# A change to a kernel

A Trainium2 kernel in raw Bass. Each change is traced through the code before it is run; then its result is given, and at the end why.

## The inputs

From the reference program:

~~~python
kernel_name = 'mk_prb_d1_jaxref_r4_5f0852'
~~~

The reference program's inputs, by name, type and shape:

~~~text
L0_attn_x: float32 [4, 512, 1024]
L0_attn_Wq: float32 [1024, 1024]
L0_attn_bq: float32 [1024]
L0_attn_Wk: float32 [1024, 1024]
L0_attn_bk: float32 [1024]
L0_attn_Wv: float32 [1024, 1024]
L0_attn_bv: float32 [1024]
L0_attn_Wo: float32 [1024, 1024]
L0_attn_bo: float32 [1024]
L0_ffn_gate_q: int32 [3584, 1024]
L0_ffn_gate_s: float32 [3584, 8]
L0_ffn_up_q: int32 [3584, 1024]
L0_ffn_up_s: float32 [3584, 8]
L0_ffn_down_q: int32 [1024, 3584]
L0_ffn_down_s: float32 [1024, 28]
~~~

## The kernel

This version passes the check below. Parts that the changes do not touch are left out, as marked.

~~~python
from contextlib import ExitStack
import numpy as np
import concourse.bass as bass
from concourse import mybir
F32 = mybir.dt.float32
F16 = mybir.dt.float16
I32 = mybir.dt.int32
ALU = mybir.AluOpType
ACT = mybir.ActivationFunctionType
AX_X = mybir.AxisListType.X
P = 128
HI, LO = 0, 1
BANK = 512
def build(nc, x_in, Wq, bq, Wk, bk, Wv, bv, Wo, bo, gate_q, gate_s, up_q, up_s, down_q, down_s, out):
    B, S, H = x_in.shape
    T = B * S
    KT = H // P
    DH = 32
    NH = H // DH
    TG = P // DH
    GROUPS = P // TG
    INTER = gate_q.shape[0]
    NI = INTER // P
    TT = T // P
    HALF = T // 2
    CHUNK = T // 4
    CT = CHUNK // P
    EPS = 1e-5
    THRESH = 0.001
    INV_SQRT_D = float(np.float32(1.0 / np.sqrt(DH)))
    W_SCALE = 64.0
    ROWS = 8
    W_UNSCALE = 1.0 / W_SCALE
# ... lines 34 to 36 left out
    ctx_dram = nc.dram_tensor("ctx_scratch", [TT, P, TG, 2, KT, GROUPS], F16).ap()
    xt_dram = nc.dram_tensor("xt_scratch", [TT, P, 2, KT, P], F16).ap()
    with ExitStack() as whole:
        def sem(name):
            return whole.enter_context(nc.semaphore(name))
        def sb(stack, name, shape, dt):
            return stack.enter_context(nc.sbuf_tensor(name, shape, dt))
# ... lines 44 to 46 left out
        psum = whole.enter_context(nc.psum_tensor("banks", [P, 8, BANK], F32))
        with ExitStack() as st:
            wt = sb(st, "wt", [P, 3, 2, KT, H], F16)
            bias_qkv = sb(st, "bias_qkv", [P, 3, H], F32)
            x_tile = sb(st, "x_tile", [P, H], F32)
# ... lines 52 to 57 left out
            with ExitStack() as s1:
                w_rows = sb(s1, "w_rows", [P, ROWS, H], F32)
            with ExitStack() as s2:
                turned = sb(s2, "turned", [P, 3, P * NH], F16)
                probs_t = sb(s2, "probs_t", [P, GROUPS * P], F16)
                stacks = sb(s2, "stacks", [P, 3, NH, 4 * DH], F16)
                s_c = sb(s2, "s_c", [P, GROUPS, DH], F32)
                p_c = sb(s2, "p_c", [P, GROUPS, DH], F32)
                p_stack = sb(s2, "p_stack", [P, GROUPS, 4, DH], F16)
                ctx_parts = sb(s2, "ctx_parts", [P, TG, 2, KT, GROUPS], F16)
        LOWER = 74 * 1024
        lower = sb(whole, "lower", [P, LOWER // 4], F32)
# ... lines 70 to 74 left out
        def carve(*wanted):
            at, views = 0, []
            for shape, dt in wanted:
                n = int(np.prod(shape))
                words = n // 2 if dt == F16 else n
                view = lower[:, at:at + words]
                view = view if dt == F32 else view.bitcast(dt)
                names = "abcde"[:len(shape)]
                views.append(view.rearrange(f"p ({' '.join(names)}) -> p {' '.join(names)}",
                                            **dict(zip(names[1:], shape[1:]))))
                at += words
            assert at * 4 <= LOWER
            return views
        wo_rows, ctx_a, wo_t, ctx_b = carve(((2, H), F32), ((CT * TG, 2, KT, GROUPS), F16),
                                            ((2, KT, H), F16), ((CT * TG, 2, KT, GROUPS), F16))
        ctx_t = (ctx_a, ctx_b)
        q_raw, q_16, gu_t, down_t, g_acc, u_acc, h_sb, h_parts, down_tmp = carve(
# ... lines 92 to 96 left out
        const_ready = sem("const_ready")
        w_loaded = [sem(f"w_loaded{k}") for k in range(ROWS)]
        w_turned = sem("w_turned")
        w_hi = sem("w_hi")
        w_lo = sem("w_lo")
        bias_loaded = [sem(f"bias_loaded{k}") for k in range(4)]
        bias_turned = sem("bias_turned")
# ... lines 104 to 154 left out
        h_hi = sem("h_hi")
        h_lo = sem("h_lo")
        down_done = sem("down_done")
        down_copied = sem("down_copied")
        down_added = sem("down_added")
        tail_done = sem("tail_done")
        tail_added = sem("tail_added")
        res_loaded = [sem(f"res_loaded{k}") for k in range(4)]
        y_stored = sem("y_stored")
        anchors = sem("anchors")
        def anchor(eng):
            eng.sem_inc(anchors, 1)
        block = whole.enter_context(nc.Block())
        GATE, UP, DOWN = 0, 1, 2
        Q, K, V = 0, 1, 2
        STEPS = [["S0"], ["S1"], ["S2"], ["S3"], ["X"], ["T4"], ["T5"], [], ["T6"], [], ["T7"], [], [], ["R0"],
                 ["R1"], ["R2"], ["R3", "V0"], ["V1"], [], ["V2"], ["V3"], [], [], []]
        QUARTERS = len(STEPS)
        STATS_AT, ROOT_AT, NORM_AT, SHIFT_AT, EXP_AT, MASK_AT, DIVIDE_AT, P_AT = 0, 2, 2, 3, 5, 7, 7, 8
        LAST_UNITS = (QUARTERS - 2) // 2
        def walk(eng, first, body):
            first()
            body(1)
            with eng.Fori(2, TT - 1) as i:
                body(i)
            body(TT - 1)
            body(TT)
        BATCH_AT = {17: 0, 19: 1, 21: 2, 23: 3}
        BIAS_AT = {10: 0, 13: 1, 15: 2}
        STATS_1, ROOT_1, NORM_1, X_1 = 10, 11, 12, 13
        def opening(weights, first_x, quarter, second_x):
            first_x()
            for w in range(ROWS):
                weights(w)
            for w in range(ROWS, 3 * KT):
                weights(w)
                quarter(w - ROWS)
                second_x(w)
            for s in range(3 * KT - ROWS, 3 * KT):
                quarter(s)
        def steps_of(i, s):
            for name in STEPS[s]:
                kind, n = name[0], int(name[1:] or 0)
                if kind == "X":
                    if not isinstance(i, int) or i + 1 < TT:
                        yield kind, n
                elif kind == "R":
                    if projects(i):
                        yield kind, n
                else:
                    yield kind, n
        def wo_half(part, n2):
            n, k = n2 // 2, 4 * (n2 % 2)
            return wo_t[:, part, k:k + 4, n * P:(n + 1) * P]
        def wo_bank():
            return psum[:, 1, :].rearrange("p (k r) -> p k r", r=P)
        def output_bank(n):
            return n % 2 if n > KT else 0
        def projects(i):
            return not (isinstance(i, int) and i == TT)
        def wait_pos(eng, s, value):
            if not isinstance(value, int) or value > 0:
                eng.wait_ge(s, value)
        BATCH_BANK = 2
        def pair(n):
            return psum[:, 4 + 2 * n:6 + 2 * n, :].rearrange("p b c -> p (b c)")
        bias_rows = s_c[:].rearrange("p g d -> p (g d)")
        def rows_landed(w):
            return sum(16 if n < 2 * KT else 16 * TG for n in range(w % ROWS, w + 1, ROWS))
        def weight_pair(w):
            n = (4, 6, 2)[w % 3]
            return psum[:, n:n + 2, :].rearrange("p b c -> p (b c)")
        def batch_bank(m):
            return psum[:, BATCH_BANK + m % 2, :].bitcast(F16)
        def s_pair(k):
            return k % 2
        def v_pair(k):
            return (k + 1) % 2
        def block_of(k, r):
            src = pair(v_pair(k)).rearrange("p (g r a b) -> p r b a g", r=TG, a=KT, b=TG)
            return src[r * DH:(r + 1) * DH, r, :, :, :]
        def context_block(k, r, part):
            return ctx_parts[r * DH:(r + 1) * DH, :, part, :, 8 * k:8 * k + 8]
        def unit_view(u):
            return unit32[:, u % 2, :].rearrange("p (h d) -> p h d", d=DH)
        def stack_view(u, part):
            mat, x0 = u // 2, (u % 2) * (NH // 2)
            places = ((0, 1) if part == HI else (2, 3)) if mat == 0 else ((0, 2) if part == HI else (1, 3))
            return [stacks[:, mat, x0:x0 + NH // 2, n * DH:(n + 1) * DH] for n in places]
        k_turns = turned[:, K, :].rearrange("p (x t) -> p x t", t=P)
        def batch_matrix(m):
            return Q if m < 4 else V
        def batch_dest(eng, j, m):
            if batch_matrix(m) == Q:
                wait_pos(eng, s_done, j * 4)
            else:
                wait_pos(eng, pv_done, j * 4)
            return turned[:, batch_matrix(m), :].rearrange("p (t x) -> p t x", x=NH)\
                [:, :, 8 * (m % 4):8 * (m % 4) + 8]
        def batch_source(m):
            return batch_bank(m).rearrange("p (x t) -> p t x", t=P)
        FIRST_DOWN = 16
        EARLY = 16 - FIRST_DOWN // 2
        def downs(t, idx):
            if idx % 2:
                return
            if idx >= FIRST_DOWN and has_prev(t):
                yield 1, (idx - FIRST_DOWN) // 2
            if idx < FIRST_DOWN and not (isinstance(t, int) and t < 2):
                yield 2, EARLY + idx // 2
        def by_dve(d):
            return d % 8 in (0, 2)
        def slow_rank(d):
            return sum(not by_dve(e) for e in range(d))
        SLOTS = []
        for unit in range(32):
# ... lines 271 to 273 left out
        GU_SLOT = {unit: n for n, (kind, unit) in enumerate(SLOTS) if kind == "gu"}
        DOWN_SLOT = {unit: n for n, (kind, unit) in enumerate(SLOTS) if kind == "down"}
        def in_use(t, slot):
            kind, unit = SLOTS[slot]
            return kind == "gu" or not isinstance(t, int) or t >= 2 or (t == 1 and unit >= FIRST_DOWN)
        def is_first(slot):
            kind, unit = SLOTS[slot]
            return kind == "gu" and unit // 2 % 8 == 0
        def units_made(t, slot):
            before = (0, 32)[t] if isinstance(t, int) and t < 2 else 36 * t - 6
            return before + sum(in_use(t, n) for n in range(slot + 1))
        def adds_made(t, slot):
            before = (0, 28)[t] if isinstance(t, int) and t < 2 else 32 * t - 6
            return before + sum(in_use(t, n) and not is_first(n) for n in range(slot + 1))
        def has_prev(t):
            return not (isinstance(t, int) and t == 0)
        def has_next(t):
            return not (isinstance(t, int) and t == NI - 1)
        OUT = -1
        LEAD = 11
        TAIL = [(NI - 2, d) for d in range(EARLY, 16)] + [(NI - 1, d) for d in range(LEAD)]
# ... lines 295 to 297 left out
        def by_pool(item):
            return item[1] % 3 == 1 if item[0] == OUT else item[1] in (1, 3, 6, 9, 11, 14)
        TAIL_FROM = 12 * (NI - 2) + 6
        TAIL_POOL = [item for item in TAIL if by_pool(item)]
        TAIL_FAST = [item for item in TAIL if not by_pool(item)]
        def made_by(items, half):
            return 1 + max(n for n, (t, d) in enumerate(items) if t == NI - 1 and d // 8 == half)
        CONV_GATE, CONV_DOWN, CONV_UP = 9, 25, 29
        HI_AT0, HI_AT1 = 3, 13
        SILU_AT = {19: 0, 27: 1}
        POOL_AT = {0: ("h", 0), 4: ("l", 0), 7: ("h", 1), 18: ("l", 1)}
        def gu_pair(n):
            return psum[:, 2 * n:2 * n + 2, :].rearrange("p b c -> p (b c)")
        def turned_weights(mat, t):
            if mat == DOWN:
                return down_t[:, :, :, :].rearrange("p a k o -> p (a k o)")[:, bass.ds((t % 2) * KT * P, KT * P)]
            return gu_t[:, mat, :, :].rearrange("p k o -> p (k o)")
        h_flat = h_parts.rearrange("p a b c d -> p (a b c d)")
        def h_part(t, half, part):
            return h_flat[:, bass.ds((t % 2) * (4 * HALF) + (half * 2 + part) * HALF, HALF)]
        def tiles(eng, body):
            body(0)
            body(1)
            with eng.Fori(2, NI - 1) as t:
                body(t)
            body(NI - 1)
        @block.tensor
        def _(pe):
            mm, turn = nc.tensor.matmul, nc.tensor.transpose
            pe.wait_ge(const_ready, 2)
            def weights(w):
                pe.wait_ge(w_loaded[w % ROWS], rows_landed(w))
                wait_pos(pe, w_hi, w - 2)
                wait_pos(pe, w_lo, w - 2)
                for k in range(KT):
                    last = turn(weight_pair(w)[:, k * P:(k + 1) * P], w_rows[:, w % ROWS, k * P:(k + 1) * P],
                                ident32[:])
                last.then_inc(w_turned, 1)
            def project(i, s):
                u, ks = s // 4, range(2 * (s % 4), 2 * (s % 4) + 2)
                if s == 0:
                    pe.wait_ge(x_turned, i * 16 + 16)
                if s % 4 == 0:
                    wait_pos(pe, unit_copied, i * 6 + (u - 1))
                for k in ks:
                    for n, (wp, xp) in enumerate(((HI, HI), (LO, HI), (HI, LO))):
                        at = (i % 2) * (2 * KT * P) + (xp * KT + k) * P
                        last = mm(psum[:, u % 2, :], xt_tile[:, :, :].rearrange("p a b -> p (a b)")[:, bass.ds(at, P)],
                                  wt[:, u // 2, wp, k, (u % 2) * BANK:(u % 2 + 1) * BANK],
                                  start=(k == 0 and n == 0), stop=(k == KT - 1 and n == 2))
                if s % 4 == 3:
                    last.then_inc(unit_done, 1)
            def batch(j, m):
                mat = batch_matrix(m)
                if m % 4 == 0:
                    pe.wait_ge(unit_lo, j * 6 + (2 * mat + 2))
                wait_pos(pe, batch_out[m % 2], j * 4 + m // 2)
                for n in range(8):
                    last = turn(batch_bank(m)[:, n * P:(n + 1) * P], stacks[:, mat, 8 * (m % 4) + n, :], ident16[:])
                last.then_inc(batch_done, 1)
            def scores(j, k):
                if k == 0:
                    pe.wait_ge(batch_out[0], j * 4 + 2)
                    pe.wait_ge(batch_out[1], j * 4 + 2)
                    pe.wait_ge(k_turned, j * 16 + 16)
                    wait_pos(pe, ctx_lo, j * 4)
                elif k >= 2:
                    pe.wait_ge(s_out, j * 4 + (k - 1))
                for n in range(8):
                    at = (8 * k + n) * P
                    last = mm(pair(s_pair(k))[:, n * P:(n + 1) * P], turned[:, Q, at:at + P],
                              k_turns[:, :, TG * (8 * k + n):TG * (8 * k + n + 1)], start=True, stop=True)
                last.then_inc(s_done, 1)
            def head_products(j, k):
                if k == 0:
                    pe.wait_ge(batch_out[0], j * 4 + 4)
                    pe.wait_ge(batch_out[1], j * 4 + 4)
                    pe.wait_ge(s_out, j * 4 + 4)
                elif k >= 2:
                    pe.wait_ge(ctx_lo, j * 4 + (k - 1))
                pe.wait_ge(p_turned[k], j * 16 + 16)
                for n in range(8):
                    at = (8 * k + n) * P
                    last = mm(pair(v_pair(k))[:, n * P:(n + 1) * P], turned[:, V, at:at + P],
                              probs_t[:, at:at + P], start=True, stop=True)
                last.then_inc(pv_done, 1)
            def first_quarter(s):
                pe.wait_ge(w_hi, 4 * (s // 4) + 4)
                pe.wait_ge(w_lo, 4 * (s // 4) + 4)
                project(0, s)
                if s in BATCH_AT:
                    pe.wait_ge(w_hi, 3 * KT)
                    pe.wait_ge(w_lo, 3 * KT)
                    batch(0, BATCH_AT[s])
            def turn_wo(n2):
                n, half = n2 // 2, n2 % 2
                pe.wait_ge(wo_loaded[n % 2], 16 * (n // 2 + 1))
                if n2 == 0:
                    pe.wait_ge(unit_copied, TT * 6)
                else:
                    pe.wait_ge(wo_hi, n2)
                    pe.wait_ge(wo_lo, n2)
                for k in range(4):
                    last = turn(psum[:, 1, k * P:(k + 1) * P],
                                wo_rows[:, n % 2, (4 * half + k) * P:(4 * half + k + 1) * P], ident32[:])
                last.then_inc(wo_turned, 1)
            def output_unit(n, ks):
                c, ho = n // KT, n % KT
                if ks[0] == 0:
                    if n < KT:
                        pe.wait_ge(wo_hi, 2 * n + 2)
                        pe.wait_ge(wo_lo, 2 * n + 2)
                    if ho == 0:
                        pe.wait_ge(ctx_loaded[c % 2], 16 * (c // 2 + 1))
                    if n and n != KT + 1:
                        pe.wait_ge(proj_out, n if n <= KT else n - 1)
                for k in ks:
                    for m, (wp, cp) in enumerate(((HI, HI), (HI, LO), (LO, HI))):
                        last = mm(psum[:, output_bank(n), :], wo_t[:, wp, k, ho * P:(ho + 1) * P],
                                  ctx_t[c % 2][:, :, cp, k, :], start=(k == 0 and m == 0),
# ... lines 418 to 438 left out
            def first_tile():
                opening(weights, lambda: None, first_quarter, lambda w: None)
# ... lines 441 to 443 left out
            def pair_free(t, slot):
                tile_of, before = (t, slot - 3) if slot >= 3 else (t - 1, slot + 33)
                if slot < 3 and not has_prev(t):
                    return
                if not in_use(tile_of, before):
                    before -= 3
                if is_first(before):
                    unit = SLOTS[before][1]
                    pe.wait_ge(gu_first, tile_of * 4 + (2 * (unit // 16) + unit % 2 + 1))
                else:
                    pe.wait_ge(gu_added, adds_made(tile_of, before))
            def gate_up(t, idx):
                mat, g, half = idx // 16, idx // 2 % 8, idx % 2
                slot = GU_SLOT[idx]
                if idx in (0, 16):
                    pe.wait_ge(q_ready[mat], 16 * t + 16)
                pair_free(t, slot)
                for c in range(2):
                    for part in (HI, LO):
                        last = mm(psum[:, 2 * (slot % 3) + c, :], gu_t[:, mat, g, :],
                                  xt[:, (2 * half + c) * CT:(2 * half + c + 1) * CT, part, g, :],
                                  start=(part == HI), stop=(part == LO))
                last.then_inc(gu_done, 1)
            def down_fast(t, back, idx, d):
                slot = DOWN_SLOT[idx]
                down_operands(t - back, d)
                pair_free(t, slot)
                down_half(2 * (slot % 3), t - back, d, 0)
                down_half(2 * (slot % 3) + 1, t - back, d, 1).then_inc(gu_done, 1)
            def down_operands(t, d):
                if d == 0:
                    pe.wait_ge(q_ready[DOWN], 16 * t + 16)
                if d % 8 == 0:
                    pe.wait_ge(h_lo, t * 2 + (d // 8 + 1))
            def down_half(bank, t, d, c):
                half, ho = d // 8, d % 8
                weights = down_t[:, :, :, :].rearrange("p a k o -> p (a k o)")
                for part in (HI, LO):
                    at = (t % 2) * (4 * HALF) + ((half * 2 + part) * HALF + c * BANK)
                    last = mm(psum[:, bank, :], weights[:, bass.ds((t % 2) * (KT * P) + ho * P, P)],
                              h_flat[:, bass.ds(at, BANK)], start=(part == HI), stop=(part == LO))
                return last
            def down(t, d, n):
                down_operands(t, d)
                for c in range(2):
                    wait_pos(pe, down_copied, 2 * n + (c - 1))
                    down_half(6 + c, t, d, c).then_inc(down_done, 1)
# ... lines 491 to 493 left out
            def tile(t):
                for idx in range(32):
                    gate_up(t, idx)
                    for back, d in downs(t, idx):
                        if by_dve(d):
                            down_fast(t, back, idx, d)
                        else:
                            down(t - back, d, 12 * (t - back) + slow_rank(d))
# ... lines 502 to 504 left out
            def turn_out(u, pair_at, done, halves):
                for k in range(KT):
                    last = turn(psum[:, pair_at + k // 4, (k % 4) * P:(k % 4 + 1) * P],
                                acc[:, u // 8, k, (u % 8) * P:(u % 8 + 1) * P], ident32[:])
                    if k == KT - 1 or (halves and k == KT // 2 - 1):
                        last.then_inc(done, 1)
            for t, d in TAIL:
                pool_n = TAIL_FROM + slow
                if t == OUT and d % 8 == 0:
                    pe.wait_ge(down_added, 2 + TAIL_FROM + made_by(TAIL_POOL, d // 8))
                    pe.wait_ge(tail_added, made_by(TAIL_FAST, d // 8))
                if by_pool((t, d)):
                    if t == OUT:
                        pe.wait_ge(down_copied, 2 * pool_n)
                        turn_out(d, 6, down_done, True)
                    else:
                        down(t, d, pool_n)
                    slow += 1
                else:
                    if fast < 3:
                        pe.wait_ge(gu_added, adds_made(NI - 1, 33 + fast))
                    else:
                        pe.wait_ge(tail_added, fast - 2)
                    if t == OUT:
                        turn_out(d, 2 * (fast % 3), tail_done, False)
                    else:
                        down_operands(t, d)
                        down_half(2 * (fast % 3), t, d, 0)
                        down_half(2 * (fast % 3) + 1, t, d, 1).then_inc(tail_done, 1)
                    fast += 1
        @block.scalar
        def _(act):
            run = nc.scalar.activation
            def weights(w):
                act.wait_ge(w_turned, w + 1)
                run(wt[:, w // KT, HI, :, (w % KT) * P:(w % KT + 1) * P],
                    weight_pair(w).rearrange("p (k r) -> p k r", r=P), ACT.Copy,
                    scale=W_SCALE).then_inc(w_hi, 1)
            def root(i):
                act.wait_ge(ln_var, i + 1)
                run(ln_small[:, 3:4], ln_small[:, 2:3], ACT.Sqrt).then_inc(ln_std, 1)
            def x_part(i):
                act.wait_ge(xn_ready, i + 1)
                wait_pos(act, x_turned, i * 16)
                run(x_parts[:, HI, :], x_tile[:], ACT.Copy).then_inc(x_hi, 1)
            def unit_part(i, u):
                act.wait_ge(unit_copied, i * 6 + (u + 1))
                if u // 2 == K:
                    wait_pos(act, k_turned, i * 16)
                elif not isinstance(i, int) or i:
                    act.wait_ge(batch_done, i * 8 + (2 * (u // 2) - 4))
                dst, src = stack_view(u, HI), unit_view(u)
                for n in range(2):
                    last = run(dst[n], src, ACT.Copy)
                last.then_inc(unit_hi, 1)
            def batch_copy(j, m):
                act.wait_ge(batch_done, j * 8 + (m + 1))
                dst = batch_dest(act, j, m)
                run(dst, batch_source(m), ACT.Copy).then_inc(batch_out[0], 1)
            def scores_out(j, k):
                act.wait_ge(s_done, j * 4 + (k + 1))
                if k == 0:
                    wait_pos(act, mask_done, j)
                src = pair(s_pair(k)).rearrange("p (g h r) -> p g r h", r=TG, h=NH)
                for r in range(TG):
                    last = run(s_c[r * DH:(r + 1) * DH, 8 * k:8 * k + 8, :],
                               src[r * DH:(r + 1) * DH, :, r, :], ACT.Copy, scale=INV_SQRT_D)
                last.then_inc(s_out, 1)
            def exponentials(j):
                act.wait_ge(shifted, j + 1)
                run(p_c[:], p_c[:], ACT.Exp).then_inc(exp_done, 1)
            def prob_hi(j, q):
                if q == 0:
                    act.wait_ge(norm_done, j + 1)
                wait_pos(act, p_turned[q], j * 16)
                for n in range(2):
                    last = run(p_stack[:, 8 * q:8 * q + 8, n, :], p_c[:, 8 * q:8 * q + 8, :], ACT.Copy)
                last.then_inc(p_hi, 1)
            def head_products_hi(j, k):
                act.wait_ge(pv_done, j * 4 + (k + 1))
                if k == 0:
                    wait_pos(act, ctx_stored, j * 64)
                for r in range(TG):
                    last = run(context_block(k, r, HI), block_of(k, r), ACT.Copy)
                last.then_inc(ctx_hi, 1)
            def wo_part(n2):
                act.wait_ge(wo_turned, n2 + 1)
                if n2 == 0:
                    act.wait_ge(bias_loaded[3], 16)
                    act.wait_ge(unit_done, 6 * TT)
                run(wo_half(HI, n2), wo_bank(), ACT.Copy, scale=W_SCALE).then_inc(wo_hi, 1)
            def output_out(n):
                c, ho = n // KT, n % KT
                act.wait_ge(proj_done, n + 1)
                run(acc[:, c // 2, ho, (c % 2) * CHUNK:(c % 2 + 1) * CHUNK]
                    .rearrange("p (t g r) -> p t g r", g=GROUPS, r=TG),
                    psum[:, output_bank(n), :].rearrange("p (t r g) -> p t g r", r=TG, g=GROUPS), ACT.Identity,
                    bias=bias_o[:, ho:ho + 1], scale=W_UNSCALE).then_inc(proj_out, 1)
            def tile_2(i):
                for s in range(QUARTERS):
# ... lines 605 to 630 left out
            def first_quarter(s):
                if s % 4 == 0 and s:
                    unit_part(0, s // 4 - 1)
                if BATCH_AT.get(s, 1) % 2 == 0:
                    batch_copy(0, BATCH_AT[s])
                if s == QUARTERS - 1:
                    unit_part(0, 5)
            def second_x(w):
                if w == ROOT_1:
                    root(1)
                if w == X_1:
                    x_part(1)
            def first_tile():
                opening(weights, lambda: x_part(0), first_quarter, second_x)
            walk(act, first_tile, tile_2)
            def conv(mat, t):
                act.wait_ge(q_loaded[mat], t * 16 + 16)
                wait_pos(act, q_ready[mat], 16 * t)
                run(q_16[:, mat, :], q_raw[:, mat, :], ACT.Copy).then_inc(q_conv[mat], 1)
            act.wait_ge(xt_stored, 16 * TT)
            act.wait_ge(ctx_lo, TT * 4)
# ... lines 652 to 657 left out
            def first_group(t, mat, half):
                acc_of, scale = (g_acc, gate_scale) if mat == GATE else (u_acc, up_scale)
                act.wait_ge(gu_done, units_made(t, GU_SLOT[16 * mat + half]))
                if mat == UP:
                    wait_pos(act, h_done, t * 2 + (half - 1))
                else:
                    wait_pos(act, silu_done, t * 2 + (half - 1))
                anchor(act)
                run(acc_of[:, half, :], gu_pair(GU_SLOT[16 * mat + half] % 3), ACT.Copy,
                    scale=scale[:, :, :].rearrange("p t k -> p (t k)")[:, bass.ds(t * KT, 1)]).then_inc(gu_first, 1)
            def silu(t, half):
                act.wait_ge(gu_added, adds_made(t, GU_SLOT[14 + half]))
                wait_pos(act, h_lo, t * 2 + (half - 1))
                wait_pos(act, h_hi, t * 2 + (half - 1))
                run(h_sb[:, half, :], g_acc[:, half, :], ACT.Silu).then_inc(silu_done, 1)
            def hidden_hi(t, half):
                act.wait_ge(h_done, t * 2 + (half + 1))
                run(h_part(t, half, HI), h_sb[:, half, :], ACT.Copy).then_inc(h_hi, 1)
            def down_copy(t, d, n):
                scale = 1.0
                if not (isinstance(t, int) and t == OUT):
                    scale = down_scale[:, :, :].rearrange("p h t -> p (h t)")[:, bass.ds(t + (d % 8) * NI, 1)]
                act.wait_ge(down_added, n + 1)
                buffer = (n if isinstance(n, int) else slow_rank(d)) % 2
                for c in range(2):
                    act.wait_ge(down_done, 2 * n + (c + 1))
                    anchor(act)
                    run(down_tmp[:, buffer, c * BANK:(c + 1) * BANK], psum[:, 6 + c, :], ACT.Copy, scale=scale)\
                        .then_inc(down_copied, 1)
            def tile(t):
# ... lines 688 to 703 left out
            tiles(act, tile)
            for n, (t, d) in enumerate(TAIL_POOL):
                if n in (1, 3):
                    hidden_hi(NI - 1, n // 2)
                down_copy(t, d, TAIL_FROM + n)
        @block.vector
        def _(dve):
            v = nc.vector
            def layer_stats(i):
                dve.wait_ge(x_loaded, i * 16 + 16)
                for c in range(2):
                    v.bn_stats(stats[:, c, :], x_tile[:, c * 512:(c + 1) * 512]).then_inc(ln_stats, 1)
                dve.wait_ge(ln_stats, i * 2 + 2)
                anchor(dve)
                v.bn_aggr(ln_small[:, 0:2], stats[:, :, :]).then_inc(ln_mv, 1)
                dve.wait_ge(ln_mv, i + 1)
                v.tensor_scalar(ln_small[:, 2:3], ln_small[:, 1:2], EPS, None, ALU.add).then_inc(ln_var, 1)
            def layer_norm(i):
                dve.wait_ge(ln_std, i + 1)
                v.reciprocal(ln_small[:, 4:5], ln_small[:, 3:4]).then_inc(ln_rstd, 1)
                dve.wait_ge(ln_rstd, i + 1)
                v.tensor_scalar(x_tile[:], x_tile[:], ln_small[:, 0:1], ln_small[:, 4:5],
                                ALU.subtract, ALU.mult).then_inc(xn_ready, 1)
            def x_part(i):
                dve.wait_ge(x_hi, i + 1)
                v.tensor_tensor(x_parts[:, LO, :], x_tile[:], x_parts[:, HI, :], ALU.subtract).then_inc(x_lo, 1)
            def weights(w):
                at = slice((w % KT) * P, (w % KT + 1) * P)
                dve.wait_ge(w_hi, w + 1)
                v.scalar_tensor_tensor(out=wt[:, w // KT, LO, :, at],
                                       in0=weight_pair(w).rearrange("p (k r) -> p k r", r=P), scalar=W_SCALE,
                                       in1=wt[:, w // KT, HI, :, at], op0=ALU.mult,
                                       op1=ALU.subtract).then_inc(w_lo, 1)
            def unit_copy(i, u):
                dve.wait_ge(unit_done, i * 6 + (u + 1))
                wait_pos(dve, unit_lo, i * 6 + (u - 1))
                v.scalar_tensor_tensor(out=unit32[:, u % 2, :], in0=psum[:, u % 2, :], scalar=W_UNSCALE,
                                       in1=bias_qkv[:, u // 2, (u % 2) * BANK:(u % 2 + 1) * BANK],
                                       op0=ALU.mult, op1=ALU.add).then_inc(unit_copied, 1)
            def batch_copy(j, m):
                dve.wait_ge(batch_done, j * 8 + (m + 1))
                dst = batch_dest(dve, j, m)
                v.tensor_copy(dst, batch_source(m)).then_inc(batch_out[1], 1)
            def over_heads(ap):
                return ap.rearrange("p (g a) -> p g a", a=1).broadcast_to((P, GROUPS, DH))
            def softmax_shift(j):
                dve.wait_ge(s_out, j * 4 + 4)
                v.tensor_reduce(sums[:, 0, :], s_c[:], AX_X, ALU.max).then_inc(row_max, 1)
                dve.wait_ge(row_max, j + 1)
                wait_pos(dve, p_lo, j * 4)
                v.tensor_tensor(p_c[:], s_c[:], over_heads(sums[:, 0, :]), ALU.subtract).then_inc(shifted, 1)
            def softmax_mask(j):
                dve.wait_ge(exp_done, j + 1)
                v.scalar_tensor_tensor(out=p_c[:], in0=s_c[:], scalar=THRESH, in1=p_c[:],
                                       op0=ALU.is_gt, op1=ALU.mult).then_inc(mask_done, 1)
                dve.wait_ge(mask_done, j + 1)
                v.tensor_reduce(sums[:, 1, :], p_c[:], AX_X, ALU.add).then_inc(sum_done, 1)
            def softmax_divide(j):
                dve.wait_ge(sum_done, j + 1)
                v.reciprocal(sums[:, 2, :], sums[:, 1, :]).then_inc(recip_done, 1)
                dve.wait_ge(recip_done, j + 1)
                v.tensor_tensor(p_c[:], p_c[:], over_heads(sums[:, 2, :]), ALU.mult).then_inc(norm_done, 1)
            def head_products_lo(j, k):
                dve.wait_ge(ctx_hi, j * 4 + (k + 1))
                for r in range(TG):
                    last = v.tensor_tensor(context_block(k, r, LO), block_of(k, r), context_block(k, r, HI),
                                           ALU.subtract)
                last.then_inc(ctx_lo, 1)
            def wo_part(n2):
                dve.wait_ge(wo_hi, n2 + 1)
                v.scalar_tensor_tensor(out=wo_half(LO, n2), in0=wo_bank(), scalar=W_SCALE, in1=wo_half(HI, n2),
                                       op0=ALU.mult, op1=ALU.subtract).then_inc(wo_lo, 1)
            def tile_2(i):
                more = not isinstance(i, int) or i + 1 < TT
# ... lines 778 to 803 left out
            def first_quarter(s):
                if s in (4, 12):
                    dve.wait_ge(bias_loaded[s // 8], 16)
                if s == 20:
                    dve.wait_ge(bias_turned, 1)
                if s % 4 == 0 and s:
                    unit_copy(0, s // 4 - 1)
                if s == QUARTERS - 1:
                    unit_copy(0, 5)
                if BATCH_AT.get(s, 0) % 2:
                    batch_copy(0, BATCH_AT[s])
            def second_x(w):
                if w == STATS_1:
                    layer_stats(1)
                if w == NORM_1:
                    layer_norm(1)
                if w == X_1:
                    x_part(1)
            def first_tile():
                opening(weights, lambda: x_part(0), first_quarter, second_x)
            walk(dve, first_tile, tile_2)
            dve.wait_ge(scales_loaded, 3 * 16)
            def add_group(t, idx):
                mat, g, half = idx // 16, idx // 2 % 8, idx % 2
                acc_of, scale = (g_acc, gate_scale) if mat == GATE else (u_acc, up_scale)
                slot = GU_SLOT[idx]
                dve.wait_ge(gu_done, units_made(t, slot))
# ... lines 831 to 834 left out
                v.scalar_tensor_tensor(
                    out=acc_of[:, half, :], in0=gu_pair(slot % 3),
                    scalar=scale[:, :, :].rearrange("p t k -> p (t k)")[:, bass.ds(t * KT + g, 1)],
                    in1=acc_of[:, half, :], op0=ALU.mult, op1=ALU.add).then_inc(gu_added, 1)
            def hidden(t, half):
                dve.wait_ge(silu_done, t * 2 + (half + 1))
                dve.wait_ge(gu_added, adds_made(t, GU_SLOT[30 + half]))
                v.tensor_tensor(h_sb[:, half, :], h_sb[:, half, :], u_acc[:, half, :], ALU.mult).then_inc(h_done, 1)
            def hidden_lo(t, half):
                dve.wait_ge(h_hi, t * 2 + (half + 1))
                v.tensor_tensor(h_part(t, half, LO), h_sb[:, half, :], h_part(t, half, HI), ALU.subtract)\
                    .then_inc(h_lo, 1)
            def add_fast(t, back, idx, d):
                slot, half, ho = DOWN_SLOT[idx], d // 8, d % 8
                dve.wait_ge(gu_done, units_made(t, slot))
                if not isinstance(t, int) or t - back > 0:
                    dve.wait_ge(gu_added, adds_made(t - 1, slot))
                v.scalar_tensor_tensor(
                    out=acc[:, half, ho, :], in0=gu_pair(slot % 3),
                    scalar=down_scale[:, :, :].rearrange("p h t -> p (h t)")[:, bass.ds(t + (ho * NI - back), 1)],
                    in1=acc[:, half, ho, :], op0=ALU.mult, op1=ALU.add).then_inc(gu_added, 1)
            def tile(t):
                for idx in range(32):
                    if idx // 2 % 8:
                        add_group(t, idx)
                    for back, d in downs(t, idx):
                        if by_dve(d):
                            add_fast(t, back, idx, d)
# ... lines 863 to 866 left out
            for n, (t, d) in enumerate(TAIL_FAST):
# ... lines 868 to 873 left out
                else:
# ... lines 875 to 877 left out
                    v.scalar_tensor_tensor(
                        out=acc[:, half, ho, :], in0=gu_pair(n % 3), scalar=down_scale[:, ho, t:t + 1],
                        in1=acc[:, half, ho, :], op0=ALU.mult, op1=ALU.add).then_inc(tail_added, 1)
        @block.gpsimd
        def _(pool):
# ... lines 883 to 889 left out
            def lo_part(dst, src, hi):
                return g.tensor_tensor(dst, src, hi, ALU.subtract)
            def unit_part(i, u):
                pool.wait_ge(unit_hi, i * 6 + (u + 1))
                src, hi = unit_view(u), stack_view(u, HI)
                for n in range(2):
                    last = lo_part(stack_view(u, LO)[n], src, hi[n])
                last.then_inc(unit_lo, 1)
            def prob_lo(j, q):
                pool.wait_ge(p_hi, j * 4 + (q + 1))
                at = slice(8 * q, 8 * q + 8)
                for n in range(2):
                    last = lo_part(p_stack[:, at, 2 + n, :], p_c[:, at, :], p_stack[:, at, n, :])
                last.then_inc(p_lo, 1)
            def tile_2(i):
                for s in range(QUARTERS):
                    if s == P_AT:
                        for q in range(4):
                            prob_lo(i - 1, q)
                    if s % 4 == 3 and projects(i):
                        unit_part(i, s // 4)
            def first_units():
                for u in range(6):
                    unit_part(0, u)
                    if u == 1:
                        pool.wait_ge(bias_loaded[V], 16)
                        g.tensor_copy(bias_qkv[:, V, :].rearrange("p (d h) -> p d h", h=NH),
                                      bias_rows.rearrange("p (h d) -> p d h", d=DH)).then_inc(bias_turned, 1)
            walk(pool, first_units, tile_2)
            pool.sem_inc(down_added, 2)
            def add_down(at, half, ho):
                pool.wait_ge(down_copied, at * 2 + 2)
                pool.wait_ge(down_added, at + 1)
                buffer = (at if isinstance(at, int) else slow_rank(8 * half + ho)) % 2
                g.tensor_tensor(acc[:, half, ho, :], acc[:, half, ho, :], down_tmp[:, buffer, :],
                                ALU.add).then_inc(down_added, 1)
            def hidden(t, half):
                pool.wait_ge(silu_done, t * 2 + (half + 1))
                pool.wait_ge(gu_added, adds_made(t, GU_SLOT[30 + half]))
                g.tensor_tensor(h_sb[:, half, :], h_sb[:, half, :], u_acc[:, half, :], ALU.mult).then_inc(h_done, 1)
            def hidden_lo(t, half):
                pool.wait_ge(h_hi, t * 2 + (half + 1))
                g.tensor_tensor(h_part(t, half, LO), h_sb[:, half, :], h_part(t, half, HI), ALU.subtract)\
                    .then_inc(h_lo, 1)
            def tile(t):
                for idx in range(32):
                    for back, d in downs(t, idx):
                        if not by_dve(d):
                            add_down(12 * (t - back) + slow_rank(d), d // 8, d % 8)
                    if idx in POOL_AT and has_prev(t):
                        kind, half = POOL_AT[idx]
                        if kind == "h":
                            hidden(t - 1, half)
                        else:
                            hidden_lo(t - 1, half)
            tiles(pool, tile)
            for n, (t, d) in enumerate(TAIL_POOL):
                at = TAIL_FROM + n
                if t == OUT:
                    pool.wait_ge(down_copied, at * 2 + 2)
                    pool.wait_ge(res_loaded[d // 4], 16)
                    g.tensor_tensor(x_res[:, d, :], x_res[:, d, :], down_tmp[:, at % 2, :], ALU.add)\
                        .then_inc(down_added, 1)
                else:
                    add_down(at, d // 8, d % 8)
        @block.sync
        def _(sp):
            sp.dma_start(x_tile[:], x_rows[0:P, :]).then_inc(x_loaded, 16)
            def load_w(w):
                if w >= ROWS:
                    sp.wait_ge(w_turned, w - ROWS + 1)
                if w < 2 * KT:
                    sp.dma_start(w_rows[:, w % ROWS, :], (Wq, Wk)[w // KT][(w % KT) * P:(w % KT + 1) * P, :])\
                        .then_inc(w_loaded[w % ROWS], 16)
                else:
                    by_dim = Wv.rearrange("(h d) k -> d h k", d=DH)
                    for n in range(TG):
                        sp.dma_start(w_rows[n * NH:(n + 1) * NH, w % ROWS, :], by_dim[(w % KT) * TG + n, :, :])\
                            .then_inc(w_loaded[w % ROWS], 16)
            def load_x(i):
                sp.wait_ge(x_lo, i)
                sp.dma_start(x_tile[:], x_rows[bass.ds(i * P, P), :]).then_inc(x_loaded, 16)
            def xt_slot(i):
                return xt_tile[:, :, :].rearrange("p a b -> p (a b)")[:, bass.ds((i % 2) * (2 * KT * P), 2 * KT * P)]
            def turn_x(i):
                sp.wait_ge(x_lo, i + 1)
                anchor(sp)
                if not isinstance(i, int) or i > 1:
                    sp.wait_ge(xt_stored, i * 16 - 16)
                    anchor(sp)
                    sp.wait_ge(unit_done, i * 6 - 6)
                    anchor(sp)
                sp.dma_start_transpose(xt_slot(i).rearrange("p (n t) -> p n t", t=P),
                                       x_parts[:, :, :].rearrange("p a b -> p (a b)")).then_inc(x_turned, 16)
            def store_xt(i):
                sp.wait_ge(x_turned, i * 16 + 16)
                anchor(sp)
                src = xt_slot(i)
                sp.dma_start(xt_dram.rearrange("t p a k c -> t p (a k c)")[bass.ds(i, 1), :, :]
                             .rearrange("t p c -> (t p) c"), src).then_inc(xt_stored, 16)
            for w in range(ROWS):
                load_w(w)
            turn_x(0)
            load_x(1)
            for w in range(ROWS, 3 * KT):
                load_w(w)
                if w in BIAS_AT:
                    n = BIAS_AT[w]
                    sp.dma_start((bias_qkv[:, Q, :], bias_qkv[:, K, :], bias_rows)[n],
                                 (bq, bk, bv)[n].rearrange("(a n) -> a n", a=1).broadcast_to((P, H)))\
                        .then_inc(bias_loaded[n], 16)
                if w == X_1 + ROWS:
                    turn_x(1)
            sp.dma_start(bias_o[:], bo.rearrange("(g p) -> p g", p=P),
                         allow_slow_non_contiguous=True).then_inc(bias_loaded[3], 16)
            def store_context(j):
                sp.wait_ge(ctx_lo, j * 4 + 4)
                anchor(sp)
                tile = ctx_dram.rearrange("t p r a k g -> t p (r a k g)")[bass.ds(j, 1), :, :]\
                    .rearrange("t (b d) (r c) -> (t d) b r c", d=DH, r=TG)
                for r in range(TG):
                    sp.dma_start(tile[:, :, r, :], ctx_parts[r * DH:(r + 1) * DH, :, :, :, :]
                                 .rearrange("p b a k g -> p b (a k g)")).then_inc(ctx_stored, 16)
            def turn_k(i):
                if isinstance(i, int) and i == 0:
                    sp.wait_ge(w_turned, 3 * KT)
                sp.wait_ge(unit_lo, i * 6 + (2 * K + 2))
                anchor(sp)
                wait_pos(sp, s_done, i * 4)
                anchor(sp)
                sp.dma_start_transpose(k_turns, stacks[:, K, :, :].rearrange("p x c -> p (x c)"))\
                    .then_inc(k_turned, 16)
            def turn_probs(j, q):
                sp.wait_ge(p_lo, j * 4 + (q + 1))
                if q == 0:
                    anchor(sp)
                    wait_pos(sp, pv_done, j * 4)
                anchor(sp)
                at = slice(8 * q, 8 * q + 8)
                sp.dma_start_transpose(probs_t[:, :].rearrange("p (g c) -> p g c", c=P)[:, at, :],
                                       p_stack[:, at, :, :].rearrange("p g n h -> p (g n h)"))\
                    .then_inc(p_turned[q], 16)
            def load_context(c):
                sp.dma_start(ctx_t[c % 2].rearrange("p (t r) a k g -> p t (r a k g)", r=TG),
                             ctx_dram[c * CT:(c + 1) * CT].rearrange("t p r a k g -> p t (r a k g)"))\
                    .then_inc(ctx_loaded[c % 2], 16)
            def load_wo(n):
                if n >= 2:
                    sp.wait_ge(wo_turned, 2 * (n - 1))
                sp.dma_start(wo_rows[:, n % 2, :], Wo[n * P:(n + 1) * P, :]).then_inc(wo_loaded[n % 2], 16)
# ... lines 1040 to 1064 left out
            def first_tile():
                store_xt(0)
                turn_k(0)
                store_xt(1)
# ... lines 1069 to 1084 left out
            def load_q(mat, t):
                wait_pos(sp, q_conv[mat], t)
                anchor(sp)
                if mat == DOWN:
                    sp.dma_start(q_raw[:, DOWN, :].rearrange("p (h i) -> p h i", i=P),
                                 down_q[:, bass.ds(t * P, P)].rearrange("(h p) i -> p h i", p=P))\
                        .then_inc(q_loaded[mat], 16)
                else:
                    src = gate_q if mat == GATE else up_q
                    sp.dma_start(q_raw[:, mat, :], src[bass.ds(t * P, P), :]).then_inc(q_loaded[mat], 16)
# ... lines 1095 to 1112 left out
            def tile(t):
                load_q(GATE, t + 1)
                load_q(UP, t + 1)
                turn_q(GATE, t + 1)
                turn_q(DOWN, t)
                load_q(DOWN, t + 1)
                turn_q(UP, t + 1)
# ... lines 1120 to 1136 left out
_INS = ["L0_attn_x", "L0_attn_Wq", "L0_attn_bq", "L0_attn_Wk", "L0_attn_bk", "L0_attn_Wv", "L0_attn_bv",
        "L0_attn_Wo", "L0_attn_bo", "L0_ffn_gate_q", "L0_ffn_gate_s", "L0_ffn_up_q", "L0_ffn_up_s",
        "L0_ffn_down_q", "L0_ffn_down_s"]
_OUTS = [((4, 512, 1024), "float32")]
def kernel(**inputs):
# ... lines 1142 to 1147 left out
    for name in _INS:
        a = _np.ascontiguousarray(inputs[name])
        arrays[f"in_{name}_dram"] = a
        args.append(nc.dram_tensor(f"in_{name}_dram", a.shape, _mybir.dt.from_np(a.dtype), kind="ExternalInput").ap())
    for i, (shape, dtype) in enumerate(_OUTS):
        dt = _mybir.dt.from_np(_np.dtype(dtype))
        args.append(nc.dram_tensor(f"out_{i}_dram", shape, dt, kind="ExternalOutput").ap())
# ... lines 1155 to 1159 left out
~~~

## The check

Each version is built for the chip and then run in the instruction-level simulator with its race detector on. The run must end, and the outputs must be finite and agree with the reference within bounds. A version can fail by a data race, a semaphore race, a deadlock, NaN or inf, wrong values, a read of memory that it has not written, or a refusal by the build. The simulator fills memory that was never written with NaN and refuses most reads of bytes that still belong to an earlier tile.

## Change 1, to the kernel above

~~~diff
--- before.py
+++ after.py
@@ -220,10 +220,18 @@
             return psum[:, 4 + 2 * n:6 + 2 * n, :].rearrange("p b c -> p (b c)")
         bias_rows = s_c[:].rearrange("p g d -> p (g d)")
         def rows_landed(w):
-            return sum(16 if n < 2 * KT else 16 * TG for n in range(w % ROWS, w + 1, ROWS))
+            return 16 * (w // ROWS + 1)
         def weight_pair(w):
             n = (4, 6, 2)[w % 3]
             return psum[:, n:n + 2, :].rearrange("p b c -> p (b c)")
+        def weight_source(w):
+            return weight_pair(w).rearrange("p (k h d) -> p k h d", h=TG, d=DH)
+        def weight_place(w, part):
+            place = wt[:, w // KT, part, :, :]
+            at = slice((w % KT) * TG, (w % KT + 1) * TG)
+            if w // KT == V:
+                return place.rearrange("p k (d h) -> p k h d", h=NH)[:, :, at, :]
+            return place.rearrange("p k (h d) -> p k h d", d=DH)[:, :, at, :]
         def batch_bank(m):
             return psum[:, BATCH_BANK + m % 2, :].bitcast(F16)
         def s_pair(k):
@@ -537,9 +545,7 @@
             run = nc.scalar.activation
             def weights(w):
                 act.wait_ge(w_turned, w + 1)
-                run(wt[:, w // KT, HI, :, (w % KT) * P:(w % KT + 1) * P],
-                    weight_pair(w).rearrange("p (k r) -> p k r", r=P), ACT.Copy,
-                    scale=W_SCALE).then_inc(w_hi, 1)
+                run(weight_place(w, HI), weight_source(w), ACT.Copy, scale=W_SCALE).then_inc(w_hi, 1)
             def root(i):
                 act.wait_ge(ln_var, i + 1)
                 run(ln_small[:, 3:4], ln_small[:, 2:3], ACT.Sqrt).then_inc(ln_std, 1)
@@ -728,11 +734,9 @@
                 dve.wait_ge(x_hi, i + 1)
                 v.tensor_tensor(x_parts[:, LO, :], x_tile[:], x_parts[:, HI, :], ALU.subtract).then_inc(x_lo, 1)
             def weights(w):
-                at = slice((w % KT) * P, (w % KT + 1) * P)
                 dve.wait_ge(w_hi, w + 1)
-                v.scalar_tensor_tensor(out=wt[:, w // KT, LO, :, at],
-                                       in0=weight_pair(w).rearrange("p (k r) -> p k r", r=P), scalar=W_SCALE,
-                                       in1=wt[:, w // KT, HI, :, at], op0=ALU.mult,
+                v.scalar_tensor_tensor(out=weight_place(w, LO), in0=weight_source(w), scalar=W_SCALE,
+                                       in1=weight_place(w, HI), op0=ALU.mult,
                                        op1=ALU.subtract).then_inc(w_lo, 1)
             def unit_copy(i, u):
                 dve.wait_ge(unit_done, i * 6 + (u + 1))
@@ -958,14 +962,8 @@
             def load_w(w):
                 if w >= ROWS:
                     sp.wait_ge(w_turned, w - ROWS + 1)
-                if w < 2 * KT:
-                    sp.dma_start(w_rows[:, w % ROWS, :], (Wq, Wk)[w // KT][(w % KT) * P:(w % KT + 1) * P, :])\
-                        .then_inc(w_loaded[w % ROWS], 16)
-                else:
-                    by_dim = Wv.rearrange("(h d) k -> d h k", d=DH)
-                    for n in range(TG):
-                        sp.dma_start(w_rows[n * NH:(n + 1) * NH, w % ROWS, :], by_dim[(w % KT) * TG + n, :, :])\
-                            .then_inc(w_loaded[w % ROWS], 16)
+                sp.dma_start(w_rows[:, w % ROWS, :], (Wq, Wk, Wv)[w // KT][(w % KT) * P:(w % KT + 1) * P, :])\
+                    .then_inc(w_loaded[w % ROWS], 16)
             def load_x(i):
                 sp.wait_ge(x_lo, i)
                 sp.dma_start(x_tile[:], x_rows[bass.ds(i * P, P), :]).then_inc(x_loaded, 16)
~~~

### Trace

1. The hunks, in diff order:
 - `rows_landed(w)` becomes `16 * (w // ROWS + 1)`: thresholds on `w_loaded[0..7]`.
 - New `weight_source` views the PSUM pair (banks 4-5, 6-7 or 2-3) as p k h d.
 - New `weight_place` views `wt[:, mat, part]`, with the heads slice `at`, and with d-major columns for V.
 - ACT `weights`: destination and source go through the new views; `w_hi` is unchanged.
 - DVE `weights`: out, in0 and in1 go through the new views; `w_lo` is unchanged.
 - SP `load_w`: V rows come in by one contiguous DMA instead of four gathered ones.

2. Semaphore counts. KT = 8, NH = 32, TG = 4, ROWS = 8, so w runs 0..23. For w = 0 the slot-0 threshold is 16, for w = 8 it is 32, for w = 16 it is 48. Each load now adds exactly 16. The old sum gave 16+16+64 = 96 at w = 16, matching four DMAs; the new 48 matches one. Does a later load of the same slot fill an earlier count? `load_w(w)` waits `w_turned >= w - 7`, and PE's turn of w-8 waited for the full earlier count. The count is sound.

3. Legality of the load. `w_rows[:, w % ROWS, :]` is 128 x 1024 fp32, and so is `Wv[(w % KT) * P : ...]`. Both sides are plain, with 4 KiB rows. The slot is freed by the same `w_turned` wait.

4. Values for Q and K. The source is 1024 = 8 x 4 x 32. The destination column is h*32+d with h in 4m..4m+3, where m = w % 8. That is columns 128m..128m+127, identical to the old slice.

5. Values for V. Source row r of block m is head 4m + r//32, dim r%32. The view `"p k (d h) -> p k h d"` with h=32 sends it to column 32d + h. The old code placed row n*32+h of block m, which was dim 4m+n of head h, at column 128m+32n+h = 32(4m+n)+h. The final content is the same. The V bias is still turned from `(h d)` to `(d h)`, so it matches.

6. Operand shape. The V destination has three free dims: k step 1024, h step 1, d step 32. The partition is dim 0. The existing `block_of` operand already reaches the Vector engine with p b a g, also three free dims, though under `tensor_tensor`. The Trainium skill does not give the pattern limit of `scalar_tensor_tensor`, so nothing printed shows a refusal. The PSUM operand is fp32, and the fp16 outputs are in SBUF. In the DVE instruction, in1 reads HI and out writes LO, which do not overlap.

7. Which columns does each V block now touch? Old w = 16 wrote V columns 0..127, w = 19 wrote 384..511, and w = 20..23 wrote 512..1023. New w = 16 writes columns 32d+0..3 for all d in 0..31. Block w = 23 writes 32d+28..31 for all d, in both column halves. So every V block writes into columns 0..511, which unit 4 reads. Do PE's waits still cover that?

8. PE waits in `first_quarter(s)`: `pe.wait_ge(w_hi, 4 * (s // 4) + 4)` and the same on `w_lo`.
 - s = 0: value 4, blocks 0..3, Q columns 0..511. Still right.
 - s = 12: value 16, all of K. Right.
 - s = 16: value 20, blocks up to w = 19. `project(0, 16)` has u = 4 and reads `wt[:, 2, wp, k, 0:512]` for k = 0, 1. It now needs w = 20..23 as well, which means value 24.
 - s = 20: value 24, complete.

9. Could another wait before s = 16 supply 24? In `opening`, PE runs weights(23), then quarter(15), then quarter(16). `weights(23)` waits `w_hi >= 21` and `w_lo >= 21`, so w = 20 is covered. This leaves w = 21, 22, 23. Quarter(15) asks only for 16. `project(0, 16)` adds `unit_copied >= 3`. DVE produces that in its quarter(12), which sits right after DVE `weights(20)` and before `weights(21)`, so it orders nothing about w = 21..23. The `x_turned` wait occurs only at s = 0. The `w_hi >= 3 * KT` waits appear under `if s in BATCH_AT`, first at s = 17, and there only after `project(0, 17)` has been issued. They come too late for s = 16 and s = 17.

10. Is the order closed in the other direction, so that ACT and DVE writes wait for the reads? ACT `weights(23)` waits `w_turned >= 24`, which PE raises before quarter(15). DVE waits for `w_hi`. Neither waits for anything after s = 16. ACT's `unit_part` calls between blocks wait for earlier copies, not for unit 4. So ACT writing `wt[:, V, HI]` columns 32d+28..31 for w = 23 and PE reading HI columns 0..511 have no ordering either way. The same holds for LO from DVE, and for w = 21 and 22. PE, ACT and DVE are independent processors synchronised only through semaphores, as the Trainium skill's architecture overview says.

11. How likely is an early read in time? After `w_lo` reaches 21, PE needs eight turns and six matmuls of quarter(15). DVE still has the LO parts of 21, 22 and 23 to make, each over 1024 PSUM elements. The Vector engine at 0.96 GHz needs over 1 µs for each. PE can therefore well reach s = 16 before block 23 is written; those bytes of `wt` would then be unwritten. That is a consequence of the same missing order.

12. Remaining places. Later tiles read `wt` only after the first tile's s = 20, which asks 24. Loads of `bias_rows` are untouched. The PSUM pairs keep their `w - 2` waits at three-deep rotation. The left-out parts of `tile_2` do not decide the first tile's opening, since `opening` and PE's `first_quarter` are printed whole.

13. Weighing. Layout, counts and shapes agree. The fault is the readiness wait at s = 16 and 17, which was sized for contiguous V blocks while each V block now spreads over all columns. The missing order exists on every schedule. The unwritten read (G) depends on timing and is the same access. The expected report is a data race on `wt` between PE's `project(0, 16)` and the ACT or DVE writes of V blocks 21..23.

Verdict before the run: it fails with a data race (chance of passing: 4 in 100).

### Result

The version was refused by the build.

~~~text
AssertionError: scalar_tensor_tensor: in1 lowers to [[49152, 128], [1024, 8], [1, 4], [32, 32]], which has 3 free dimensions of more than one element; the compiler back end takes at most two besides the partition dimension (contiguous dimensions merge: slice or rearrange the operand so that they do, or issue one scalar_tensor_tensor per outer index) (the compiler back end: "ScalarTensorTensor instruction requires 2D or 3D inputs")
  line 176, in walk: first()
  line 827, in first_tile: opening(weights, lambda: x_part(0), first_quarter, second_x)
  line 190, in opening: weights(w)
  line 738, in weights: v.scalar_tensor_tensor(out=weight_place(w, LO), in0=weight_source(w), scalar=W_SCALE,
~~~

## Trying a fix

The build refuses `in1` of the DVE `weights` instruction. For V, `weight_place(w, HI)` lowers to k [1024, 8], h [1, 4], d [32, 32]: no two merge, so three free dims stand where two are allowed. Q and K escape, because h [32, 4] and d [1, 32] merge into 128 columns; w = 16 is the first to fail. The change set it off with its V view; `out` has the same three dims. Each instruction must cover at most two, and fixing h leaves k and d in every operand. Splitting by h takes four instructions, by k eight. Step 8's missing wait remains: V units at s = 16..19 need all 24 blocks, and the build stopped before that race could show.

~~~diff
--- before.py
+++ after.py
@@ -391,6 +391,7 @@
                 last.then_inc(pv_done, 1)
             def first_quarter(s):
-                pe.wait_ge(w_hi, 4 * (s // 4) + 4)
-                pe.wait_ge(w_lo, 4 * (s // 4) + 4)
+                ready = 4 * (s // 4) + 4 if s < 16 else 3 * KT
+                pe.wait_ge(w_hi, ready)
+                pe.wait_ge(w_lo, ready)
                 project(0, s)
                 if s in BATCH_AT:
@@ -736,7 +737,10 @@
             def weights(w):
                 dve.wait_ge(w_hi, w + 1)
-                v.scalar_tensor_tensor(out=weight_place(w, LO), in0=weight_source(w), scalar=W_SCALE,
-                                       in1=weight_place(w, HI), op0=ALU.mult,
-                                       op1=ALU.subtract).then_inc(w_lo, 1)
+                for n in range(TG):
+                    last = v.scalar_tensor_tensor(out=weight_place(w, LO)[:, :, n, :],
+                                                  in0=weight_source(w)[:, :, n, :], scalar=W_SCALE,
+                                                  in1=weight_place(w, HI)[:, :, n, :], op0=ALU.mult,
+                                                  op1=ALU.subtract)
+                last.then_inc(w_lo, 1)
             def unit_copy(i, u):
                 dve.wait_ge(unit_done, i * 6 + (u + 1))
~~~

Each DVE operand keeps two free dims, k and d, and `w_lo` still rises once per block, on the last of four instructions, as `ctx_lo` does. From s = 16 PE waits for 24 on both semaphores; its turn of block 23 precedes that, and no V block waits on s = 16 or later, so no deadlock arises. The three-dim ACT output remains, but `context_block` already has that form. A left-out line is the chief risk. Chance of passing: 88 in 100.

The patched version passed the check.

The run confirms that the build accepts the four-way split and that the patched version passes, though not on a chip. It cures the refusal. The raised wait supplies the order that steps 8 to 10 found missing, but no run showed that race or tested this hunk alone. That order is needed, because in the new layout unit 4 reads columns of every V block. Q and K blocks are split too, though their operands already merged to at most two dimensions. For V, `in0` keeps two free dimensions, while k and d of `out` and `in1` merge into one, since 32 * 32 = 1024.

## Why change 1 failed

The deciding rule comes from the build message: it counts the free dimensions of a `scalar_tensor_tensor` operand after contiguous ones merge. Before the change these lines were safe because every block, V included, wrote the slice `(w % KT) * P:(w % KT + 1) * P`. Its columns form one contiguous run, so only k and that run were left.

On a chip. The build refuses this version, so no program exists and nothing reaches a chip.

The trace in hindsight. Step 6 went wrong. It listed the exact dimensions, then set them beside `block_of`, an operand of `tensor_tensor`, and concluded that nothing pointed to a refusal of `scalar_tensor_tensor`. It assumed that one Vector operation's pattern limit carries over to another. The printed code gave a hint though no proof: every `scalar_tensor_tensor` printed in the passing kernel merges to two free dimensions or fewer, and the change was the first to give it three.

Step 13 therefore wrongly counted the shapes as agreeing and ranked a simulator finding first, while a build refusal comes before any simulation.

The second fault, in steps 8 to 10, holds by recount: at s = 16 the wait is for 20, while unit 4 needs all eight V blocks, which is a count of 24. Its race report was never produced. The patched version does not have it: `ready` is `3 * KT` from s = 16 on, and both waits stand before `project(0, s)`.

To carry over. When a change re-views an operand of `scalar_tensor_tensor`, write out its steps and counts, merge what is contiguous and require at most two free dimensions of more than one element; an operand that `tensor_tensor` or `activation` accepts proves nothing for it. When a block's columns become scattered, recount separately the readiness waits of its readers.
